# Attention stage: on-chip memory layout of the scale-row staging and context-weight buffers, and the step positions of the value-preparation pipeline

A Trainium2 kernel in raw Bass, reviewed for correctness before it was run.

## The reference

~~~python
import numpy as np
import jax
import jax.numpy as jnp
def _softmax(x, axis=-1):
    return jax.nn.softmax(x, axis=axis)
def _gelu(x):
    return jax.nn.gelu(x, approximate=True)
def _silu(x):
    return jax.nn.silu(x)
def _sigmoid(x):
    return jax.nn.sigmoid(x)
def _layernorm(x, axis=-1, eps=1e-05):
    m = jnp.mean(x, axis=axis, keepdims=True)
    v = jnp.var(x, axis=axis, keepdims=True)
    return (x - m) / jnp.sqrt(v + eps)
def _scatter_add(tgt, idx, src, axis=0):
    return tgt.at[idx].add(src)
def _segment_sum(src, seg, n):
    return jax.ops.segment_sum(src, seg, n)
kernel_name = 'mk_xattn_ffn_d2_seqx_r8_659a2a'
def setup_inputs(seed: int=0):
    np.random.seed(seed)
    _w = jnp.asarray
    def _rec_inputs():
        import jax
        import jax.numpy as jnp
        _rk = jax.random.key(seed)
        x = 7.22e-05 + 1 * jax.random.normal(jax.random.fold_in(_rk, 1), (16, 56, 256), jnp.float32)
        _lenS = 56 - jax.random.randint(jax.random.fold_in(_rk, 7), (16,), 0, max(1, 56 // 4) + 1, jnp.int32)
        _lenS2 = 1500 - jax.random.randint(jax.random.fold_in(_rk, 8), (16,), 0, max(1, 1500 // 4) + 1, jnp.int32)
        _ctx_2048P = jax.random.normal(jax.random.fold_in(_rk, 11), (16, 16, 256), jnp.float32)
        _ctx_2048c = jax.random.dirichlet(jax.random.fold_in(_rk, 511), 0.3 * jnp.ones((16,), jnp.float32), (16, 1500))
        _ctx_2048t = jnp.einsum('bsk,bkd->bsd', _ctx_2048c, _ctx_2048P)
        _ctx_2048t = _ctx_2048t * jax.lax.rsqrt(jnp.mean(jnp.square(_ctx_2048t)) + 1e-12) * 0.953939
        ctx_2048 = -0.000514642 + 1.00011 * (_ctx_2048t + 0.3 * jax.random.normal(jax.random.fold_in(_rk, 611), (16, 1500, 256), jnp.float32))
        return (x, ctx_2048)
    x, ctx_2048 = _rec_inputs()
    def _L0_xattn_setup():
        import jax, jax.numpy as jnp
        import numpy as np
        D_MODEL = 256
        NUM_HEADS = 16
        HEAD_DIM = D_MODEL // NUM_HEADS
        def _fq_sym(x, axis):
            s = jnp.max(jnp.abs(x), axis=axis, keepdims=True) / 127.0
            s = jnp.maximum(s, 1e-08)
            q = jnp.clip(jnp.round(x / s), -127.0, 127.0) * s
            return x + jax.lax.stop_gradient(q - x)
        def _fq_unsigned(x, axis):
            s = jnp.max(x, axis=axis, keepdims=True) / 255.0
            s = jnp.maximum(s, 1e-08)
            q = jnp.clip(jnp.round(x / s), 0.0, 255.0) * s
            return x + jax.lax.stop_gradient(q - x)
        key = jax.random.key(seed)
        ks = jax.random.split(key, 8)
        B, N, M, C = (2, 256, 64, D_MODEL)
        return {'x': jax.random.normal(ks[0], (B, N, C), jnp.float32), 'cond': jax.random.normal(ks[1], (B, M, C), jnp.float32), 'Wq': jax.random.normal(ks[2], (C, C), jnp.float32) * 0.02, 'bq': jnp.zeros((C,), jnp.float32), 'Wkv': jax.random.normal(ks[3], (C, 2 * C), jnp.float32) * 0.02, 'bkv': jnp.zeros((2 * C,), jnp.float32), 'Wp': jax.random.normal(ks[4], (C, C), jnp.float32) * 0.02, 'bp': jnp.zeros((C,), jnp.float32)}
    _L0_xattn_all = _L0_xattn_setup()
    _L0_xattn_in = {k: v for k, v in _L0_xattn_all.items() if k in ('Wq', 'bq', 'Wkv', 'bkv', 'Wp', 'bp')}
    del _L0_xattn_all
    def _L0_ffn_setup():
        import jax, jax.numpy as jnp
        import numpy as np
        HID = 256
        N_EXP = 32
        F_EXP = 96
        TOP_K = 6
        F_SH = 192
        B, S = (1, 128)
        key = jax.random.key(seed)
        ks = jax.random.split(key, 8)
        s = 0.02
        return {'hidden_states': jax.random.normal(ks[0], (B, S, HID), dtype=jnp.float32), 'gate_w': jax.random.normal(ks[1], (HID, N_EXP), dtype=jnp.float32) * s, 'wg': jax.random.normal(ks[2], (N_EXP, HID, F_EXP), dtype=jnp.float32) * s, 'wu': jax.random.normal(ks[3], (N_EXP, HID, F_EXP), dtype=jnp.float32) * s, 'wd': jax.random.normal(ks[4], (N_EXP, F_EXP, HID), dtype=jnp.float32) * s, 'sg': jax.random.normal(ks[5], (HID, F_SH), dtype=jnp.float32) * s, 'su': jax.random.normal(ks[6], (HID, F_SH), dtype=jnp.float32) * s, 'sd': jax.random.normal(ks[7], (F_SH, HID), dtype=jnp.float32) * s}
    _L0_ffn_all = _L0_ffn_setup()
    _L0_ffn_in = {k: v for k, v in _L0_ffn_all.items() if k in ('gate_w', 'wg', 'wu', 'wd', 'sg', 'su', 'sd')}
    del _L0_ffn_all
    def _L1_xattn_setup():
        import jax, jax.numpy as jnp
        import numpy as np
        from jax import lax
        LN_EPS = 1e-05
        key = jax.random.key(seed)
        ks = jax.random.split(key, 8)
        B, S, T, D = (4, 128, 256, 256)
        scale = 0.02
        return {'Z': jax.random.normal(ks[0], (B, S, D), dtype=jnp.float32), 'kv': jax.random.normal(ks[1], (B, T, D), dtype=jnp.float32), 'decay': jnp.float32(0.9), 'W_in': jax.random.normal(ks[2], (D, D), dtype=jnp.float32) * scale, 'b_in': jnp.zeros((D,), dtype=jnp.float32), 'W_out': jax.random.normal(ks[3], (D, D), dtype=jnp.float32) * scale, 'b_out': jnp.zeros((D,), dtype=jnp.float32), 'gamma': jnp.ones((D,), dtype=jnp.float32), 'beta': jnp.zeros((D,), dtype=jnp.float32)}
    _L1_xattn_all = _L1_xattn_setup()
    _L1_xattn_in = {k: v for k, v in _L1_xattn_all.items() if k in ('decay', 'W_in', 'b_in', 'W_out', 'b_out', 'gamma', 'beta')}
    del _L1_xattn_all
    def _L1_ffn_setup():
        import jax, jax.numpy as jnp
        import numpy as np
        H = 256
        I = 176
        E = 8
        K = 2
        B, S = (4, 256)
        def _moe(x, router_w, w1, w2):
            b, s, h = x.shape
            xf = x.reshape(-1, h)
            T = xf.shape[0]
            logits = xf @ router_w.T
            topk_vals, topk_idx = jax.lax.top_k(logits, K)
            topk_w = jax.nn.softmax(topk_vals, axis=-1)
            exp_id = topk_idx.reshape(-1)
            exp_w = topk_w.reshape(-1)
            order = jnp.argsort(exp_id)
            x_sorted = xf[order // K]
            counts = jnp.bincount(exp_id, length=E).astype(jnp.int32)
            y1 = jax.lax.ragged_dot(x_sorted, jnp.swapaxes(w1, 1, 2), counts)
            gate, up = jnp.split(y1, 2, axis=-1)
            y_act = jax.nn.silu(gate) * up
            y2 = jax.lax.ragged_dot(y_act, jnp.swapaxes(w2, 1, 2), counts)
            inv = jnp.argsort(order)
            y_pairs = y2[inv] * exp_w[:, None]
            y = y_pairs.reshape(T, K, h).sum(axis=1)
            return y.reshape(b, s, h)
        key = jax.random.key(seed)
        k1, k2, k3, k4 = jax.random.split(key, 4)
        x = jax.random.normal(k1, (B, S, H), dtype=jnp.float32)
        router_w = jax.random.normal(k2, (E, H), dtype=jnp.float32) * 0.02
        w1 = jax.random.normal(k3, (E, 2 * I, H), dtype=jnp.float32) * 0.02
        w2 = jax.random.normal(k4, (E, H, I), dtype=jnp.float32) * 0.02
        return {'x': x, 'router_w': router_w, 'w1': w1, 'w2': w2}
    _L1_ffn_all = _L1_ffn_setup()
    _L1_ffn_in = {k: v for k, v in _L1_ffn_all.items() if k in ('router_w', 'w1', 'w2')}
    del _L1_ffn_all
    return {'x': x, 'ctx_2048': ctx_2048, 'L0_xattn_Wq': _L0_xattn_in['Wq'], 'L0_xattn_bq': _L0_xattn_in['bq'], 'L0_xattn_Wkv': _L0_xattn_in['Wkv'], 'L0_xattn_bkv': _L0_xattn_in['bkv'], 'L0_xattn_Wp': _L0_xattn_in['Wp'], 'L0_xattn_bp': _L0_xattn_in['bp'], 'L0_ffn_gate_w': _L0_ffn_in['gate_w'], 'L0_ffn_wg': _L0_ffn_in['wg'], 'L0_ffn_wu': _L0_ffn_in['wu'], 'L0_ffn_wd': _L0_ffn_in['wd'], 'L0_ffn_sg': _L0_ffn_in['sg'], 'L0_ffn_su': _L0_ffn_in['su'], 'L0_ffn_sd': _L0_ffn_in['sd'], 'L1_xattn_decay': _L1_xattn_in['decay'], 'L1_xattn_W_in': _L1_xattn_in['W_in'], 'L1_xattn_b_in': _L1_xattn_in['b_in'], 'L1_xattn_W_out': _L1_xattn_in['W_out'], 'L1_xattn_b_out': _L1_xattn_in['b_out'], 'L1_xattn_gamma': _L1_xattn_in['gamma'], 'L1_xattn_beta': _L1_xattn_in['beta'], 'L1_ffn_router_w': _L1_ffn_in['router_w'], 'L1_ffn_w1': _L1_ffn_in['w1'], 'L1_ffn_w2': _L1_ffn_in['w2']}
def reference(x, ctx_2048, L0_xattn_Wq, L0_xattn_bq, L0_xattn_Wkv, L0_xattn_bkv, L0_xattn_Wp, L0_xattn_bp, L0_ffn_gate_w, L0_ffn_wg, L0_ffn_wu, L0_ffn_wd, L0_ffn_sg, L0_ffn_su, L0_ffn_sd, L1_xattn_decay, L1_xattn_W_in, L1_xattn_b_in, L1_xattn_W_out, L1_xattn_b_out, L1_xattn_gamma, L1_xattn_beta, L1_ffn_router_w, L1_ffn_w1, L1_ffn_w2):
    import jax
    import jax.numpy as jnp
    def _L0_xattn_ref(x, cond, Wq, bq, Wkv, bkv, Wp, bp):
        import jax, jax.numpy as jnp
        import numpy as np
        D_MODEL = 256
        NUM_HEADS = 16
        HEAD_DIM = D_MODEL // NUM_HEADS
        def _fq_sym(x, axis):
            s = jnp.max(jnp.abs(x), axis=axis, keepdims=True) / 127.0
            s = jnp.maximum(s, 1e-08)
            q = jnp.clip(jnp.round(x / s), -127.0, 127.0) * s
            return x + jax.lax.stop_gradient(q - x)
        def _fq_unsigned(x, axis):
            s = jnp.max(x, axis=axis, keepdims=True) / 255.0
            s = jnp.maximum(s, 1e-08)
            q = jnp.clip(jnp.round(x / s), 0.0, 255.0) * s
            return x + jax.lax.stop_gradient(q - x)
        B, N, C = x.shape
        H, hd = (NUM_HEADS, HEAD_DIM)
        q = (x @ Wq + bq).reshape(1, B * N, H, hd)
        kv = (cond @ Wkv + bkv).reshape(1, -1, 2, H, hd)
        k, v = (kv[:, :, 0], kv[:, :, 1])
        scale = 1.0 / np.sqrt(hd).astype(np.float32)
        q = jnp.transpose(q * scale, (0, 2, 1, 3))
        k = jnp.transpose(k, (0, 2, 1, 3))
        v = jnp.transpose(v, (0, 2, 1, 3))
        q = _fq_sym(q, axis=-1)
        k = _fq_sym(k, axis=-1)
        v = _fq_sym(v, axis=2)
        attn = jnp.einsum('bhqd,bhkd->bhqk', q, k)
        attn = jax.nn.softmax(attn.astype(jnp.float32), axis=-1)
        attn = _fq_unsigned(attn, axis=-1)
        out = jnp.einsum('bhqk,bhkd->bhqd', attn, v)
        out = jnp.transpose(out, (0, 2, 1, 3)).reshape(B, N, C)
        return out @ Wp + bp
    def _L0_ffn_ref(hidden_states, gate_w, wg, wu, wd, sg, su, sd):
        import jax, jax.numpy as jnp
        import numpy as np
        HID = 256
        N_EXP = 32
        F_EXP = 96
        TOP_K = 6
        F_SH = 192
        B, S = (1, 128)
        orig_shape = hidden_states.shape
        x = hidden_states.reshape(-1, HID)
        scores = jax.nn.sigmoid(x @ gate_w)
        topk_w, topk_i = jax.lax.top_k(scores, TOP_K)
        topk_w = topk_w / (jnp.sum(topk_w, axis=-1, keepdims=True) + 1e-20)
        combine = jnp.sum(jax.nn.one_hot(topk_i, N_EXP, dtype=topk_w.dtype) * topk_w[..., None], axis=1)
        g = jnp.einsum('td,edf->tef', x, wg)
        u = jnp.einsum('td,edf->tef', x, wu)
        act = jax.nn.silu(g) * u
        routed = jnp.einsum('tef,efd,te->td', act, wd, combine)
        routed = routed.reshape(orig_shape)
        shared = jax.nn.silu(hidden_states @ sg) * (hidden_states @ su) @ sd
        return routed + shared
    def _L1_xattn_ref(Z, kv, decay, W_in, b_in, W_out, b_out, gamma, beta):
        import jax, jax.numpy as jnp
        import numpy as np
        from jax import lax
        LN_EPS = 1e-05
        B, T, D = kv.shape
        K = jax.nn.sigmoid(decay)
        x = jnp.einsum('btd,ed->bte', kv, W_in) + b_in
        def scan_fn(s, xt):
            s = K * s + xt
            return (s, s)
        s0 = jnp.zeros((B, D), dtype=kv.dtype)
        _, states = lax.scan(scan_fn, s0, jnp.swapaxes(x, 0, 1))
        states = jnp.swapaxes(states, 0, 1)
        proj = jnp.einsum('btd,ed->bte', states, W_out) + b_out
        summary = jnp.mean(proj, axis=1, keepdims=True)
        y = Z + summary
        mu = jnp.mean(y, axis=-1, keepdims=True)
        var = jnp.mean((y - mu) ** 2, axis=-1, keepdims=True)
        return (y - mu) / jnp.sqrt(var + LN_EPS) * gamma + beta
    def _L1_ffn_ref(x, router_w, w1, w2):
        import jax, jax.numpy as jnp
        import numpy as np
        H = 256
        I = 176
        E = 8
        K = 2
        B, S = (4, 256)
        def _moe(x, router_w, w1, w2):
            b, s, h = x.shape
            xf = x.reshape(-1, h)
            T = xf.shape[0]
            logits = xf @ router_w.T
            topk_vals, topk_idx = jax.lax.top_k(logits, K)
            topk_w = jax.nn.softmax(topk_vals, axis=-1)
            exp_id = topk_idx.reshape(-1)
            exp_w = topk_w.reshape(-1)
            order = jnp.argsort(exp_id)
            x_sorted = xf[order // K]
            counts = jnp.bincount(exp_id, length=E).astype(jnp.int32)
            y1 = jax.lax.ragged_dot(x_sorted, jnp.swapaxes(w1, 1, 2), counts)
            gate, up = jnp.split(y1, 2, axis=-1)
            y_act = jax.nn.silu(gate) * up
            y2 = jax.lax.ragged_dot(y_act, jnp.swapaxes(w2, 1, 2), counts)
            inv = jnp.argsort(order)
            y_pairs = y2[inv] * exp_w[:, None]
            y = y_pairs.reshape(T, K, h).sum(axis=1)
            return y.reshape(b, s, h)
        return _moe(x, router_w, w1, w2)
    x = x + _L0_xattn_ref(_layernorm(x, axis=-1), ctx_2048, L0_xattn_Wq, L0_xattn_bq, L0_xattn_Wkv, L0_xattn_bkv, L0_xattn_Wp, L0_xattn_bp)
    x = x + _L0_ffn_ref(_layernorm(x, axis=-1), L0_ffn_gate_w, L0_ffn_wg, L0_ffn_wu, L0_ffn_wd, L0_ffn_sg, L0_ffn_su, L0_ffn_sd)
    x = x + _L1_xattn_ref(_layernorm(x, axis=-1), ctx_2048, L1_xattn_decay, L1_xattn_W_in, L1_xattn_b_in, L1_xattn_W_out, L1_xattn_b_out, L1_xattn_gamma, L1_xattn_beta)
    x = x + _L1_ffn_ref(_layernorm(x, axis=-1), L1_ffn_router_w, L1_ffn_w1, L1_ffn_w2)
    return x
_drawn_inputs = setup_inputs
def setup_inputs(seed=0):
    import zlib
    import numpy as np
    out = dict(_drawn_inputs(seed))
    spreads = {'L0_xattn_bq': (0.0, 0.8),
     'L0_xattn_bkv': (0.0, 0.1),
     'L0_xattn_bp': (0.0, 0.1),
     'L1_xattn_b_in': (0.0, 0.1),
     'L1_xattn_b_out': (0.0, 0.1),
     'L1_xattn_gamma': (1.0, 0.2),
     'L1_xattn_beta': (0.0, 0.1)}
    factors = {'L0_xattn_Wq': 8.0,
     'L0_xattn_Wkv': 4.404,
     'L0_ffn_gate_w': 8.0,
     'L0_ffn_wg': 8.0,
     'L0_ffn_wu': 8.0,
     'L0_ffn_wd': 8.0,
     'L0_ffn_sg': 3.97,
     'L0_ffn_su': 3.897,
     'L0_ffn_sd': 3.911,
     'L1_ffn_router_w': 8.0,
     'L1_ffn_w1': 8.0,
     'L1_ffn_w2': 8.0}
    for name, (base, spread) in spreads.items():
        noise = np.random.default_rng([zlib.crc32(name.encode()), seed]).standard_normal(out[name].shape)
        drawn = base * np.exp(spread * noise) if base else spread * noise
        out[name] = jnp.asarray(drawn.astype(out[name].dtype))
    for name, factor in factors.items():
        out[name] = (out[name] * factor).astype(out[name].dtype)
    return out
~~~

## The kernel before

This version failed with a data race:

~~~text
RaceCondition: Single-core race (core 0)
WRITE(t_rows_sb) without proper synchronization with prior op WRITE(decay) which is Activation instruction #194, but this WRITE is only synchronized with Activation instructions through #193.
Prior Instruction I-9360 : ACT Activation out=[dt.float32@decay_set:[[1, 128], [1, 1]]] in=[dt.float32@decay_set:[[1, 128], [1, 1]], 0, 1, 0] func=ActivationFunctionType.Sigmoid  update:S[decay_ready]++1
Current Instruction I-9362 : ACT Activation out=[dt.bfloat16@t_rows_sb_set:[[9000, 128], [1, 1000]]] in=[dt.bfloat16@ps_sweep2_0_set:[[1024, 128], [128, 8], [1, 125]], 0, 1, 0] func=ActivationFunctionType.Copy  update:S[t_wrote]++1
~~~

Parts that the change does not touch are left out, as marked.

~~~python
import math
from contextlib import ExitStack
import concourse.bass as bass
from concourse import mybir
BATCH, SEQ, DIM = 16, 56, 256
TOK = BATCH * SEQ
LCTX = 1500
NKEY = BATCH * LCTX
HEADS, HDIM = 16, 16
P = 128
NC = DIM // P
TT = 2 * SEQ
NTT = TOK // TT
HALF = TOK // 2
TPH = HALF // TT
KT = 125
GEN = 4
NGEN = NKEY // (KT * GEN)
GK = KT * GEN
VGEN = 2 * GEN
CT = 24
CK = CT * KT
NCH = NKEY // CK
QB = P
NQB = TOK // QB
SB = 500
NPIECE = CK // SB
PARTS = 3
HROWS = PARTS * HDIM
QROWS = HDIM + HROWS
SROWS = 6
MROWS = SROWS + HROWS
ROWS1 = 64
QUAD = 32
ONES_ROW = KT
WIDE = HDIM + 1
# ... lines 37 to 40 left out
BANK = 512
ROUND = 12582912.0
HALFWORD = 8388608.0 + 25600.0
OFFSET = 1024.0
QMAX = 127.0
EPS = 1e-5
LOG255 = math.log(255.0)
TINY = 1e-8
def build(nc, t):
    f32, bf16, f16 = mybir.dt.float32, mybir.dt.bfloat16, mybir.dt.float16
    ALU, ACT, AX = mybir.AluOpType, mybir.ActivationFunctionType, mybir.AxisListType
# ... lines 52 to 54 left out
    def semaphore(name):
        return stages[-1].enter_context(nc.semaphore(name))
# ... lines 57 to 62 left out
    def two(name):
        return [semaphore(f"{name}{u}") for u in range(2)]
    def sbuf(st, name, shape, dt=f32):
        return st.enter_context(nc.sbuf_tensor(name, shape, dt))
    def psum(st, name, shape, dt=f32):
        return st.enter_context(nc.psum_tensor(name, shape, dt))
    def scratch(name, shape, dt):
        return nc.dram_tensor(name, shape, dt, kind="Internal").ap()
    dve_wrote, pool_wrote, pe_wrote = semaphore("dve_wrote"), semaphore("pool_wrote"), semaphore("pe_wrote")
# ... lines 72 to 80 left out
    NROWS = HEADS * QROWS
# ... lines 82 to 102 left out
    def constants():
        ident_ready, ident_b_ready, x_landed = semaphore("ident_ready"), semaphore("ident_b_ready"), semaphore("x_landed")
# ... lines 105 to 121 left out
    class LayerNorm:
        def __init__(self, st, x, h, tag):
# ... lines 124 to 127 left out
            self.var_ready, self.std_ready = semaphore("var_ready" + tag), semaphore("std_ready" + tag)
        def on_dve(self):
# ... lines 130 to 134 left out
            dve_done(last)
            dve.tensor_scalar(self.std[:, :], self.mv[:, :, 1], EPS, None, ALU.add).then_inc(self.var_ready, 1)
            dve.wait_ge(self.std_ready, 1).then_inc(self.std_ready, -1)
            dve_done(dve.reciprocal(self.std[:, :], self.std[:, :]))
# ... lines 139 to 161 left out
    def queries():
# ... lines 163 to 176 left out
        wq_landed, bq_landed, q_stored = semaphore("wq_landed"), semaphore("bq_landed"), semaphore("q_stored")
        h_ready, h_turned, hT_ready, q_ready = (
            semaphore(n) for n in ("hq_ready", "hq_turned", "hTq_ready", "q_ready"))
        parts_ready, pair_turned, pair_copied = (semaphore(n) for n in ("q_parts_ready", "q_turned", "q_copied"))
        rows_ready, scale_ready = semaphore("q_rows_ready"), semaphore("q_scale_ready")
        norm = LayerNorm(st, resid, h, "q")
        NPAIR = NROWS // P
# ... lines 184 to 210 left out
        def dve_program():
# ... lines 212 to 221 left out
            def per_group(x):
                return x[:, :].rearrange("p (g o) -> p g o", o=1).to_broadcast([TT, groups, HDIM])
            dve_done(dve.tensor_scalar(flat, flat, 1.0 / math.sqrt(HDIM), None, ALU.mult))
            dve_done(dve.tensor_reduce(amax[:, :], xg, axis=AX.X, op=ALU.max, apply_absolute_value=True))
            dve_done(dve.tensor_scalar(scale[:, :], amax[:, :], 1.0 / QMAX, TINY, ALU.mult, ALU.max))
# ... lines 227 to 263 left out
    NBLK = NROWS // P
    def keys_and_values():
# ... lines 266 to 281 left out
        wkv_landed, bkv_landed = semaphore("wkv_landed"), semaphore("bkv_landed")
        cx_ld, cx_free = two("cx_ld"), two("cx_free")
        kv_ready, kv_bank_free = semaphore("kv_ready"), semaphore("kv_bank_free")
        v_ready, v_out = semaphore("v_ready"), two("v_out")
        kr_ready, kq_ready, kq_free = semaphore("kr_ready"), semaphore("kq_ready"), semaphore("kq_free")
        high_ready, rest_ready = semaphore("high_ready"), semaphore("rest_ready")
        parts_free = semaphore("parts_free")
        mid_ready, low_ready = semaphore("mid_ready"), semaphore("low_ready")
        rows_ready, rows_free = semaphore("rows_ready"), semaphore("rows_free")
# ... lines 291 to 388 left out
            dve.wait_ge(bkv_landed, 16).then_inc(bkv_landed, -16)
            dve_done(dve.memset(v_amax[:, :], 0.0))
            dve.sem_inc(kv_bank_free, GEN)
            over_steps(dve, step)
            dve.wait_ge(kq_free, 2).then_inc(kq_free, -2)
            dve.wait_ge(parts_free, 2).then_inc(parts_free, -2)
        def pool_program():
            def step(n, g, s, load, more, before):
                u = s % 2
                q4, r4 = by_head(kq[u]), by_head(rest[u])
                pool.wait_ge(kr_ready, 1).then_inc(kr_ready, -1)
                pool.tensor_copy(k_scale[:, :, bass.ds(n * GEN, GEN)].rearrange("p h t -> p t h"),
                                 scales[u][:, :].rearrange("p (t h) -> p t h", t=GEN))
                pool_done(pool.tensor_tensor(q4, ints(u), per_head(scales[u]), ALU.mult))
                pool.sem_inc(kq_ready, 1)
                inv, left = (x[:, :].rearrange("p (t h) -> p t h", t=GEN) for x in (amax[u], t_rest))
                high, mid, low = (t_parts[:, i, :, bass.ds(n * GEN, GEN)].rearrange("p h t -> p t h")
                                  for i in range(PARTS))
                pool_done(pool.tensor_copy(high, inv))
                pool_done(pool.tensor_tensor(left, inv, high, ALU.subtract))
                pool_done(pool.tensor_copy(mid, left))
                pool.tensor_tensor(low, left, mid, ALU.subtract)
                pool.sem_inc(kq_free, 1)
                pool.wait_ge(high_ready, 1).then_inc(high_ready, -1)
                pool.tensor_tensor(r4, q4, part(0, u), ALU.subtract).then_inc(rest_ready, 1)
                pool.wait_ge(mid_ready, 1).then_inc(mid_ready, -1)
                pool.tensor_tensor(part(2, u), r4, part(1, u), ALU.subtract).then_inc(low_ready, 1)
            pool.sem_inc(kq_free, 2)
            over_steps(pool, step)
        def act_program():
            def store_rows(n, u):
                act.wait_ge(rows_ready, 1).then_inc(rows_ready, -1)
                act.sem_inc(parts_free, 1)
                act.wait_ge(rows_out[u], 16).then_inc(rows_out[u], -16)
                act.activation(rows[u][:, :, :].rearrange("p b (t k) -> p (b t) k", k=KT),
                               pst[:, :, :, :].rearrange("p b t k -> p (b t) k")[:, :, 0:KT], ACT.Copy)\
                   .then_inc(rows_copied, 1)
                act.wait_ge(rows_copied, 1).then_inc(rows_copied, -1)
                act.sem_inc(rows_free, 1)
                act.dma_start(k_rows.rearrange("(b p) n -> p b n", p=P)[:, :, bass.ds(n * GK, GK)],
                              rows[u][:, :, :]).then_inc(rows_out[u], 16)
            def step(n, g, s, load, more, before):
                u = s % 2
                act.wait_ge(kq_ready, 1).then_inc(kq_ready, -1)
                act.activation(part(0, u), by_head(kq[u]), ACT.Copy).then_inc(high_ready, 1)
                act.wait_ge(rest_ready, 1).then_inc(rest_ready, -1)
                act.activation(part(1, u), by_head(rest[u]), ACT.Copy).then_inc(mid_ready, 1)
                if before:
                    store_rows(n - 1, 1 - u)
            rows_copied = semaphore("rows_copied")
            for u in range(2):
                act.sem_inc(rows_out[u], 16)
            act.sem_inc(rows_free, 1)
            act.sem_inc(parts_free, 2)
            over_steps(act, step)
            store_rows(NGEN - 1, 1)
            for u in range(2):
                act.wait_ge(rows_out[u], 16).then_inc(rows_out[u], -16)
        sp_program()
        pe_program()
        dve_program()
        pool_program()
        act_program()
        st.close()
    stage(keys_and_values)
    SLOTS = 8
    LAG = 5
    QUART = HALF // 2
    START = 2
    UNITS = NQB * NPIECE
    WHOLE, SUMMED = SLOTS + 1, SLOTS + 6
    VCOLS = CT * HDIM // 2
    def attention():
        st = ExitStack()
        k1 = [sbuf(st, f"k1_{u}", [ROWS1 + HROWS, CK], bf16) for u in range(2)]
        k2 = [sbuf(st, f"k2_{u}", [MROWS, CK + P - KT], bf16) for u in range(2)]
        q1 = [sbuf(st, f"q1_{u}", [ROWS1 + HROWS, TOK], bf16) for u in range(2)]
        q2 = [sbuf(st, f"q2_{u}", [MROWS, TOK], bf16) for u in range(2)]
        sk = [sbuf(st, f"sk{u}", [KT, CT]) for u in range(2)]
        vt = [sbuf(st, f"vt{u}", [KT, CT, HDIM], f16) for u in range(2)]
        vr = sbuf(st, "vr", [KT, CT, HDIM])
        v_all = sbuf(st, "v_all", [KT, DIM])
        less = sbuf(st, "less", [KT, QUAD], f16)
        zt = [sbuf(st, f"zt{u}", [P, CT, WIDE]) for u in range(2)]
        e = [sbuf(st, f"e{i}", [P, 2, HALF]) for i in range(SLOTS)]
        r = [sbuf(st, f"r{i}", [KT, 2, HALF]) for i in range(SLOTS)]
        fold = sbuf(st, "fold", [P, 2 * QUAD])
        zeros = sbuf(st, "zeros", [KT, HALF], bf16)
        sq = sbuf(st, "sq", [QB, NQB, HEADS])
        unit_max = sbuf(st, "unit_max", [QB, NQB, NCH * NPIECE])
        run_max = sbuf(st, "run_max", [QB, NQB])
        shift = sbuf(st, "shift", [QB, NQB])
        shift_parts = sbuf(st, "shift_parts", [QB, NQB, SROWS], bf16)
        av = sbuf(st, "av", [P, HALF])
        inv_z = sbuf(st, "inv_z", [TT, TPH, 2])
        head_out = sbuf(st, "head_out", [TT, NTT, HDIM])
        s1st = ExitStack()
        TB = HEADS * NKEY // KT // P
        t_rows_sb = sbuf(s1st, "t_rows_sb", [P, PARTS, TB, KT], bf16)
        s1st.close()
        decay = sbuf(st, "decay", [P, 1])
        keep = sbuf(st, "keep", [P, LCTX])
        ones_c = sbuf(st, "ones_c", [P, LCTX])
        weight = sbuf(st, "weight", [P, LCTX])
        wsum = sbuf(st, "wsum", [P, 1])
        cb = [sbuf(st, f"cb{u}", [P, NC, LCTX]) for u in range(2)]
        prod = sbuf(st, "prod", [P, LCTX])
        csum = sbuf(st, "csum", [P, NC])
        ctx_sum = sbuf(st, "ctx_sum", [P, NC, BATCH])
        w_in = sbuf(st, "w_in", [P, NC, DIM])
        w_out = sbuf(st, "w_out", [P, NC, DIM])
        b_in = sbuf(st, "b_in", [P, NC])
        b_out = sbuf(st, "b_out", [BATCH, DIM])
        mean = sbuf(st, "mean_state", [P, NC, BATCH])
        ps1 = [psum(st, f"ps_sweep1_{i}", [P, BANK]) for i in range(4)]
        ps2 = [psum(st, f"ps_sweep2_{i}", [P, BANK]) for i in range(3)]
        psav = psum(st, "ps_av", [P, BANK])
        ps_t = [x[:, :].bitcast(bf16).rearrange("p (i k) -> p i k", k=P) for x in ps2]
        vr_ld, vr_free, v_all_ready, v_inv_ready, less_ready = (
            semaphore(n) for n in ("vr_ld", "vr_free", "v_all_ready", "v_inv_ready", "less_ready"))
        vt_ready, vs_ready, zt_ready = semaphore("vt_ready"), semaphore("vs_ready"), semaphore("zt_ready")
        t_turned, t_copied, t_stored = semaphore("t_turned"), semaphore("t_copied"), semaphore("t_stored")
        k1_ld, k1_free, k2_ld, k2_free, sk_ld, v_free, q1_ld, q1_free, q2_ld, q2_free, cb_ld, cb_free = (
            two(n) for n in ("k1_ld", "k1_free", "k2_ld", "k2_free", "sk_ld", "v_free",
                             "q1_ld", "q1_free", "q2_ld", "q2_free", "cb_ld", "cb_free"))
        e_wrote = semaphore("e_wrote")
        s2_ready, s1_ready, s1_free, head_stored = (
            semaphore(n) for n in ("s2_ready", "s1_ready", "s1_free", "head_stored"))
        e_ready, e_free, r_ready, r_free = (semaphore(n) for n in ("e_ready", "e_free", "r_ready", "r_free"))
        ones_ready, decay_landed, decay_ready = (semaphore(n) for n in ("ones_ready", "decay_landed", "decay_ready"))
        shift_ready, shift_turned, q2_ready = (semaphore(n) for n in ("shift_ready", "shift_turned", "q2_ready"))
        sums_done, av_ready, av_turned, out_ready = (
            semaphore(n) for n in ("sums_done", "av_ready", "av_turned", "out_ready"))
        bias_landed, w_landed, sq_landed = semaphore("bias_landed"), semaphore("w_landed"), semaphore("sq_landed")
        b_in_ready, x_sum_ready, mean_ready, proj_ready = (
            semaphore(n) for n in ("b_in_ready", "x_sum_ready", "mean_ready", "proj_ready"))
        fold_ready = semaphore("fold_ready")
        class Turn:
            def __init__(self):
                self.used = 0
            def next(self):
                self.used += 1
                return ps1[self.used % 4]
        def pieces(i, at, end):
            return 0 if i < at else min(UNITS, -(-UNITS * (i + 1 - at) // (end - at)))
        def span_of(second, head_start, last):
            return START if head_start and second else 0, CT - (LAG + 1 if last else 0)
        def over_chunks(eng, chunk):
            chunk(0, 0, True, False)
            with eng.Fori(0, (NCH - 2) // 2) as jj:
                for u in (1, 0):
                    chunk(jj * 2 + 2 - u, u, False, False)
            chunk(NCH - 1, 1, False, True)
        def over_heads(eng, head):
            head(0, None, None, 0)
            head(1, 0, None, 1)
            with eng.Fori(0, (HEADS - 2) // 2) as hd:
                for y in range(2):
                    head(hd * 2 + 2 + y, hd * 2 + 1 + y, hd * 2 + y, y)
            head(None, HEADS - 1, HEADS - 2, 0)
        def sp_program():
            def load_queries(h, y):
                sp.wait_ge(q1_free[y], 1).then_inc(q1_free[y], -1)
                for i in range(PARTS):
                    lo = ROWS1 + i * HDIM
                    sp.dma_start(q1[y][lo:lo + HDIM, :], q_rows[bass.ds(h * QROWS, HDIM), :]).then_inc(q1_ld[y], 16)
            def load_scaled_queries(h, y):
                sp.wait_ge(q2_free[y], 1).then_inc(q2_free[y], -1)
                sp.dma_start(q2[y][SROWS:MROWS, :], q_rows[bass.ds(h * QROWS + HDIM, HROWS), :])\
                  .then_inc(q2_ld[y], 16)
            def load_first(h, j, u):
# ... lines 560 to 582 left out
            def head(h1, h2, finished, y):
                def chunk(j, u, head_start, last):
                    if h1 is not None:
                        load_first(h1, j, u)
                    if h2 is not None:
                        load_second(h2, j, u)
                        load_values(h2, j)
                    if h1 is not None and head_start:
                        load_queries(h1, y)
                        load_scaled_queries(h1, y)
                    if h1 is None:
                        load_context(j * 2, 0)
                        load_context(j * 2 + 1, 1)
                if h2 is not None and finished is None:
                    sp.wait_ge(t_stored, 16 * SROWS * TB // 8).then_inc(t_stored, -16 * SROWS * TB // 8)
                over_chunks(sp, chunk)
            sp.dma_start(decay[:, :], bcast(t["L1_xattn_decay"], P)).then_inc(decay_landed, 16)
            sp.dma_start(sq[:, :, :], q_scale.rearrange("(b p) h -> p b h", p=QB)).then_inc(sq_landed, 16)
            over_heads(sp, head)
# ... lines 602 to 612 left out
        def pe_program():
            turn = Turn()
            def exponentials(i, g, u, y, last):
                pe.wait_ge(e_wrote, 1).then_inc(e_wrote, -1)
                if g == 1:
                    pe.sem_inc(e_ready, 1)
                if g == 1 and i == CT - 1:
                    pe.sem_inc(k2_free[u], 1)
                    if last:
# ... lines 622 to 635 left out
            def sums(i, u, part, head_end=False):
# ... lines 637 to 641 left out
                for s in range(2):
                    words = r[(i + s) % SLOTS][:, :, :].bitcast(f16)
                    for g in range(2):
                        c = (2 * s + g) * QUAD
# ... lines 646 to 649 left out
                for s in range(2):
                    for g in range(2):
                        c = (2 * s + g) * QUAD
                        last = pe.matmul(psav[c:c + WIDE, lo:hi], zt[u][0:ONES_ROW + 1, i + s, :],
                                         e[(i + s) % SLOTS][0:ONES_ROW + 1, g, lo:hi],
                                         start=False, stop=False, skip_group_check=True, tile_position=(0, c))
                if head_end:
# ... lines 657 to 698 left out
            def head(h1, h2, finished, y):
                first, second = h1 is not None, h2 is not None
                def step_sums(i, u, head_start):
                    at = i - LAG - (1 - i % 2)
                    if not second:
                        return
                    if head_start and i == LAG:
                        if finished is not None:
                            pe.wait_ge(av_ready, 1).then_inc(av_ready, -1)
                        clear_sums()
                    if at >= 0:
                        sums(at, u, 1 - i % 2)
                    elif not head_start or finished is not None:
                        sums(at + CT, 1 - u, 1 - i % 2, head_end=head_start and i == LAG - 1)
                def chunk(j, u, head_start, last):
                    n = 0
                    at, end = span_of(second, head_start, last)
                    if first and head_start:
                        pe.wait_ge(q1_ld[y], 48).then_inc(q1_ld[y], -48)
                    if second and head_start:
                        pe.wait_ge(q2_ld[1 - y], 16).then_inc(q2_ld[1 - y], -16)
                        pe.wait_ge(q2_ready, 1).then_inc(q2_ready, -1)
                    if second:
                        pe.wait_ge(k2_ld[u], 64).then_inc(k2_ld[u], -64)
                    for i in range(CT):
# ... lines 724 to 727 left out
                        for g in range(2):
                            if second:
                                w = i - 1 - (g == 0)
                                if w >= 0:
                                    exponentials(w, 1 - g, u, 1 - y, last)
                                elif not head_start:
                                    exponentials(w + CT, 1 - g, 1 - u, 1 - y, False)
                                elif finished is not None:
                                    exponentials(w + CT, 1 - g, 1 - u, y, True)
                                score(i, g, u, 1 - y)
                            if g == 0:
                                step_sums(i, u, head_start)
                            if n < todo and (g == 0 or i == CT - 1 or i % 4 == 3):
                                piece(n, u, y)
                                n += 1
                        while n < todo:
                            piece(n, u, y)
                            n += 1
                        if i == LAG and second and head_start and finished is not None:
                            turn_sums()
                        if first and last and i == CT - 2:
                            shift_rows()
                        if i == SUMMED and (last if not second else first or not last):
                            sum_values(1 - u)
                        if not second and head_start and i % 2 == 0 and i // 2 < TB * PARTS // 8:
                            turn_t_rows(i // 2)
                over_chunks(pe, chunk)
                if not second:
                    pe.wait_ge(t_copied, 3).then_inc(t_copied, -3)
            pe.wait_ge(fold_ready, 1).then_inc(fold_ready, -1)
# ... lines 758 to 763 left out
            for i in (CT - 4, CT - 2):
                for part in range(2):
                    sums(i, 1, part, head_end=(i == CT - 2 and part == 1))
            pe.wait_ge(av_ready, 1).then_inc(av_ready, -1)
            turn_sums()
# ... lines 769 to 781 left out
        def act_program():
            def scores(i, u, v_used):
                if i == 0:
                    act.wait_ge(sk_ld[u], 16).then_inc(sk_ld[u], -16)
                if i % 2 == 0:
                    act.wait_ge(e_free, 2).then_inc(e_free, -2)
                    if v_used and i == SLOTS - 2:
                        act.sem_inc(v_free[1 - u], 1)
                for g in range(2):
                    act.wait_ge(s2_ready, 1).then_inc(s2_ready, -1)
                    act.activation(e[i % SLOTS][0:KT, g, :], ps2[(2 * i + g) % 3][0:KT, 0:HALF], ACT.Exp,
                                   scale=sk[u][:, i:i + 1]).then_inc(e_wrote, 1)
            def copy_t_rows(n):
# ... lines 795 to 809 left out
            def head(h1, h2, finished, y):
                def chunk(j, u, head_start, last):
                    if h2 is None:
                        return
                    for i in range(CT):
                        scores(i, u, not head_start or finished is not None)
                        if head_start and finished is not None:
                            if i == LAG - 1:
                                copy_sums()
                            if i == LAG + 3:
                                store_head(finished)
                if h2 is None:
                    for n in range(TB * PARTS // 8):
                        copy_t_rows(n)
                over_chunks(act, chunk)
            t_wrote = semaphore("t_wrote")
            act.wait_ge(decay_landed, 16).then_inc(decay_landed, -16)
            act.activation(decay[:, :], decay[:, :], ACT.Sigmoid).then_inc(decay_ready, 1)
            over_heads(act, head)
            copy_sums()
            store_head(HEADS - 1)
            act.wait_ge(head_stored, 16).then_inc(head_stored, -16)
            act.wait_ge(e_free, SLOTS).then_inc(e_free, -SLOTS)
            for u in range(2):
                act.wait_ge(v_free[u], 1).then_inc(v_free[u], -1)
        def dve_program():
# ... lines 836 to 882 left out
            def weights():
                dve_done(dve.memset(ones_c[:, :], 1.0))
                dve.wait_ge(decay_ready, 1).then_inc(decay_ready, -1)
                dve_done(dve.tensor_scalar(keep[:, :], ones_c[:, :], decay[:, 0:1], None, ALU.mult))
                dve_done(dve.tensor_tensor_scan(weight[:, :], keep[:, :], ones_c[:, :], 0.0, ALU.mult, ALU.add))
                dve_done(dve.tensor_reduce(wsum[:, :], weight[:, :], axis=AX.X, op=ALU.add))
# ... lines 889 to 911 left out
                dve.sem_inc(cb_free[u], 1)
                dve_done(dve.tensor_copy(ctx_sum[:, :, bass.ds(b, 1)], csum[:, :].rearrange("p (c o) -> p c o", o=1)))
            def head(h1, h2, finished, y):
                first, second = h1 is not None, h2 is not None
                def chunk(j, u, head_start, last):
                    n = 0
                    at, end = span_of(second, head_start, last)
                    for i in range(CT):
                        while first and n < pieces(i, at, end):
                            piece(n, u, j, y, last)
                            n += 1
                        if i == LAG and second and head_start and finished is not None:
                            head_result()
                        if first and last and i == end - 1:
                            shifts(h1)
                        if first and last and i == CT - 2:
                            shift_rows(y)
                        if i == SUMMED and (last if not second else first or not last):
                            value_sums(1 - u)
                        if not second and last and i == 0:
                            value_scales()
                    if not first and head_start:
                        weights()
                    if not first:
                        weigh_context(j * 2, 0)
                        weigh_context(j * 2 + 1, 1)
                over_chunks(dve, chunk)
            for u in range(2):
                dve.sem_inc(k1_free[u], 1)
                dve.sem_inc(k2_free[u], 1)
                dve.sem_inc(q1_free[u], 1)
                dve.sem_inc(q2_free[u], 1)
                dve.sem_inc(cb_free[u], 1)
            dve.sem_inc(s1_free, 4)
            dve.sem_inc(e_free, SLOTS)
            dve.sem_inc(r_free, SLOTS)
            dve.sem_inc(head_stored, 16)
            dve.tensor_tensor(fold[:, :], ident[:, 0:2 * QUAD], ident[:, 2 * QUAD:], ALU.add).then_inc(fold_ready, 1)
            dve.wait_ge(sq_landed, 16).then_inc(sq_landed, -16)
            over_heads(dve, head)
            head_result()
            dve.wait_ge(bias_landed, 32).then_inc(bias_landed, -32)
            dve.tensor_scalar(b_in[:, :], b_in[:, :], wsum[:, 0:1], None, ALU.mult).then_inc(b_in_ready, 1)
            dve.wait_ge(x_sum_ready, 1).then_inc(x_sum_ready, -1)
            for m in range(NC):
                last = dve.tensor_scalar(mean[:, m, :], ps1[0][:, m * BATCH:(m + 1) * BATCH], b_in[:, m:m + 1], 1.0 / LCTX,
                                         ALU.add, ALU.mult)
            last.then_inc(mean_ready, 1)
            dve.wait_ge(proj_ready, 1).then_inc(proj_ready, -1)
            dve_done(dve.tensor_tensor(summary[:, :], ps1[1][0:BATCH, 0:DIM], b_out[:, :], ALU.add))
        def pool_program():
            def rounded(i):
                pool.wait_ge(e_ready, 1).then_inc(e_ready, -1)
                if i % 2 == 0:
                    pool.wait_ge(r_free, 2).then_inc(r_free, -2)
                pool.tensor_scalar(r[i % SLOTS][:, :, :], e[i % SLOTS][0:KT, :, :], 1.0, HALFWORD, ALU.mult, ALU.add)\
                    .then_inc(r_ready, 1)
            def scaled_values(h):
                pool.wait_ge(vr_ld, 16).then_inc(vr_ld, -16)
                pool_done(pool.tensor_tensor(vr[:, :, :], vr[:, :, :],
                                             v_inv[:, bass.ds(h * HDIM, HDIM)].rearrange("p (o d) -> p o d", o=1)
                                             .to_broadcast([KT, CT, HDIM]), ALU.mult))
            def whole_values(u):
                pool.wait_ge(v_free[u], 1).then_inc(v_free[u], -1)
                pool_done(pool.tensor_scalar(vt[u][:, :, :], vr[:, :, :], ROUND, ROUND, ALU.add, ALU.subtract))
                pool.sem_inc(vt_ready, 1)
                pool.sem_inc(vr_free, 1)
            def chunk(u, h):
                for i in range(CT):
                    rounded(i)
                    if h is not None and i == 2:
                        scaled_values(h)
                    if h is not None and i == WHOLE:
                        whole_values(1 - u)
            pool.memset(less[:, 0:QUAD - 3], 0.0)
            pool.memset(less[:, QUAD - 2:], 0.0)
            pool.memset(less[:, QUAD - 3:QUAD - 2], -1.0).then_inc(less_ready, 1)
            pool_done(pool.memset(zeros[:, :], 0.0))
            for u in range(2):
                pool_done(pool.memset(k2[u][:, CK:], 0.0))
                pool_done(pool.memset(zt[u][:, :, :], 0.0))
                pool_done(pool.memset(zt[u][:, :, HDIM:], 1.0))
                pool_done(pool.affine_select(out=zt[u][:, :, HDIM:], in_=zt[u][:, :, HDIM:], compare_op=ALU.is_ge,
                                             fill=0.0, base=KT - 1, pattern=[[0, CT]], channel_multiplier=-1))
            for i in range(SLOTS):
                pool_done(pool.memset(e[i][3 * QUAD:, :, :], OFFSET))
            pool.sem_inc(ones_ready, 1)
            pool.partition_all_reduce(v_all[:, :], v_amax[:, :], KT, bass.bass_isa.ReduceOp.absmax)\
                .then_inc(v_all_ready, 1)
            for u in range(2):
                pool.sem_inc(v_free[u], 1)
            pool.sem_inc(vr_free, 1)
            pool.wait_ge(v_inv_ready, 1).then_inc(v_inv_ready, -1)
            scaled_values(0)
            whole_values(0)
            with pool.Fori(0, HEADS - 1) as h:
                with pool.Fori(0, (NCH - 2) // 2):
                    for u in range(2):
                        chunk(u, h)
                chunk(0, h)
                chunk(1, h + 1)
            with pool.Fori(0, (NCH - 2) // 2):
                for u in range(2):
                    chunk(u, HEADS - 1)
            chunk(0, HEADS - 1)
            chunk(1, None)
            pool.wait_ge(vr_free, 1).then_inc(vr_free, -1)
            pool.wait_ge(r_free, SLOTS).then_inc(r_free, -SLOTS)
        sp_program()
        pe_program()
        act_program()
        dve_program()
        pool_program()
        st.close()
    stage(attention)
    def experts(st, tag, hT, comb, acc, n_exp, f, w_gu, w_dn):
        gu_w = [sbuf(st, f"gu_w{tag}{u}", [P, NC, 2 * f]) for u in range(2)]
        dn_w = [sbuf(st, f"dn_w{tag}{u}", [f, DIM]) for u in range(2)]
        gate = sbuf(st, "gate" + tag, [f, 2, HALF])
        hid = [sbuf(st, f"hid{tag}{u}", [f, 2, HALF]) for u in range(2)]
        cw = sbuf(st, "cw" + tag, [TT, NTT, 1])
        psg = psum(st, "ps_gate" + tag, [f, 2, BANK])
        psu = psum(st, "ps_up" + tag, [f, 2, BANK])
        psd = psum(st, "ps_down" + tag, [TT, NTT, DIM])
        gu_ld, gu_free, dn_ld, dn_free = (two(n + tag) for n in ("gu_ld", "gu_free", "dn_ld", "dn_free"))
        gu_ready, up_free, gate_ready, hid_ready, dn_ready, dn_read = (
            semaphore(n + tag) for n in ("gu_ready", "up_free", "gate_ready", "hid_ready", "dn_ready", "dn_read"))
        def over_experts(eng, step):
            with eng.Fori(0, (n_exp - 4) // 2) as i:
                for u in range(2):
                    step(i * 2 + u, u, 0)
            for left in (4, 3, 2, 1):
                step(n_exp - left, left % 2, left)
        def sp_program():
            def load_gu(x, u):
                sp.dma_start(gu_w[u][:, :, :].rearrange("p c n -> p (c n)"),
                             w_gu[bass.ds(x, 1), :, :].rearrange("e p n -> (e p) n")).then_inc(gu_ld[u], 16)
            def load_dn(x, u):
                sp.dma_start(dn_w[u][:, :], w_dn[bass.ds(x, 1), :, :].rearrange("e p n -> (e p) n"))\
                  .then_inc(dn_ld[u], 16)
            def step(x, u, left):
                if left != 1:
                    sp.wait_ge(gu_free[1 - u], 1).then_inc(gu_free[1 - u], -1)
                    if left not in (2, 3):
                        load_gu(x + 3, 1 - u)
                sp.wait_ge(dn_free[u], 1).then_inc(dn_free[u], -1)
                if left not in (1, 2):
                    load_dn(x + 2, u)
            for u in range(2):
# ... lines 1061 to 1089 left out
        def act_program():
# ... lines 1091 to 1093 left out
            hidden()
            over_experts(act, lambda x, u, left: hidden() if left != 1 else None)
        def dve_program():
            def hidden(u):
# ... lines 1098 to 1139 left out
    def first_block():
# ... lines 1141 to 1155 left out
        w_landed, bp_landed, attn_landed = semaphore("w0_landed"), semaphore("bp_landed"), semaphore("attn_landed")
        a_ready, a_turned, aT_ready, a_proj = (semaphore(n) for n in ("a_ready", "a_turned", "aT_ready", "a_proj"))
        h_ready, h_turned, hT_ready, gated = (semaphore(n) for n in ("h0_ready", "h0_turned", "hT0_ready", "gated0"))
        pad_ready, score_ready = semaphore("pad_ready"), semaphore("score_ready")
# ... lines 1160 to 1179 left out
        def dve_program():
# ... lines 1181 to 1196 left out
            dve_done(dve.tensor_reduce(total[:, :], mask[:, :, :], axis=AX.X, op=ALU.add))
            dve_done(dve.tensor_scalar(total[:, :], total[:, :], 1e-20, None, ALU.add))
            dve_done(dve.reciprocal(total[:, :], total[:, :]))
            dve_done(dve.tensor_tensor(comb[:, :, 0:N_EXP0], mask[:, :, :], per_token(total, N_EXP0), ALU.mult))
# ... lines 1201 to 1210 left out
    def second_block():
# ... lines 1212 to 1230 left out
        rw_landed, gb_landed, sel_ready, summed = (
            semaphore(n) for n in ("rw_landed", "gb_landed", "sel_ready", "summed"))
        h_ready, h_turned, hT_ready, routed = (semaphore(n) for n in ("h1_ready", "h1_turned", "hT1_ready", "routed"))
        diff_ready, exp_ready = semaphore("diff_ready"), semaphore("exp_ready")
# ... lines 1235 to 1295 left out
    out_stored = semaphore("out_stored")
# ... lines 1297 to 1299 left out
def kernel(**inputs):
# ... lines 1301 to 1332 left out
    t = {n: nc.dram_tensor("in_" + n, v.shape, f32, kind="ExternalInput").ap() for n, v in arrays.items()}
    t["out"] = nc.dram_tensor("out_0", (TOK, DIM), f32, kind="ExternalOutput").ap()
# ... lines 1335 to 1338 left out
~~~

## The change

The staging buffer `t_rows_sb` is used only while head 0 runs its first sweep, so its bytes are reused for the context-weighting buffers that only the last pass needs. `decay` is loaded and put through the sigmoid at the start of the stage, so it now has its own bytes below the reused region. The change also moves GpSimd's scaling of the next chunk's values from step 2 to step 6, when the load has had longer to arrive. The value sums on TensorE and VectorE move from step 14 to step 13.

~~~diff
--- before.py
+++ after.py
@@ -455,9 +455,9 @@
     LAG = 5
     QUART = HALF // 2
     START = 2
     UNITS = NQB * NPIECE
-    WHOLE, SUMMED = SLOTS + 1, SLOTS + 6
+    WHOLE, SUMMED = SLOTS + 1, SLOTS + 5
     VCOLS = CT * HDIM // 2
     def attention():
         st = ExitStack()
         k1 = [sbuf(st, f"k1_{u}", [ROWS1 + HROWS, CK], bf16) for u in range(2)]
@@ -481,13 +481,13 @@
         shift_parts = sbuf(st, "shift_parts", [QB, NQB, SROWS], bf16)
         av = sbuf(st, "av", [P, HALF])
         inv_z = sbuf(st, "inv_z", [TT, TPH, 2])
         head_out = sbuf(st, "head_out", [TT, NTT, HDIM])
+        decay = sbuf(st, "decay", [P, 1])
         s1st = ExitStack()
         TB = HEADS * NKEY // KT // P
         t_rows_sb = sbuf(s1st, "t_rows_sb", [P, PARTS, TB, KT], bf16)
         s1st.close()
-        decay = sbuf(st, "decay", [P, 1])
         keep = sbuf(st, "keep", [P, LCTX])
         ones_c = sbuf(st, "ones_c", [P, LCTX])
         weight = sbuf(st, "weight", [P, LCTX])
         wsum = sbuf(st, "wsum", [P, 1])
@@ -978,9 +978,9 @@
                 pool.sem_inc(vr_free, 1)
             def chunk(u, h):
                 for i in range(CT):
                     rounded(i)
-                    if h is not None and i == 2:
+                    if h is not None and i == SLOTS - 2:
                         scaled_values(h)
                     if h is not None and i == WHOLE:
                         whole_values(1 - u)
             pool.memset(less[:, 0:QUAD - 3], 0.0)
~~~

## The check

The check is the build for the chip, then a run in the instruction-level simulator with its race detector on. The run must end, and the outputs must be finite and agree with the reference within bounds. The ways it can end:

A. it passes
B. a data race: two accesses to the same memory (SBUF, PSUM or DRAM) that nothing orders, a PSUM bank conflict among them
C. a semaphore race: a wait that different increments can meet, or an increment or clear that is not ordered with a wait and can change what the wait sees
D. deadlock or hang: instructions wait on each other for ever, whether the build finds the cycle, the simulator stops, or the run times out
E. NaN or inf turns up in an output or on the way
F. wrong values: finite, but they differ from the reference by more than the check allows
G. a read of memory that was never written or still holds another tile's data, or an access out of bounds
H. the build refuses the kernel: no space, an operand or instruction that the hardware rules do not allow, or a check of the builder such as low-precision accumulation
I. the chip stops the program with an error

## The review, before the run

**Overlay (highest risk).** TB = 16·24000/125/128 = 24, so `t_rows_sb` takes 3·24·125·2 = 18000 bytes per partition. It is freed by `s1st.close()` before `keep`, `ones_c` and `weight` are allocated. These are 6000 bytes each, so together they cover it exactly, or with room to spare if the allocator pads.
- `decay` is now allocated before `t_rows_sb` and stays live. The ScalarE write-after-write against the sigmoid is therefore gone.
- `cb`, `w_in`, `b_in` and the other loaded buffers lie beyond the 18000 bytes. Early loads into them cannot touch the staging.

**Second use of those bytes.** `weights()` runs under `if not first and head_start`, in the pass with `h1=None`. Its first write is `dve.memset(ones_c[:, :], 1.0)`.
- It must follow the ScalarE copies into `t_rows_sb` and the DMAs that read it.
- SP waits `t_stored` for 16·6·24//8 = 288 before any second-sweep load. The decrement `-16 * SROWS * TB // 8` also evaluates to -288.
- SP then issues the k2 loads, TensorE waits `k2_ld`, and VectorE waits on TensorE results for many heads before `weights()`. The order is transitive and complete.
- `keep`, `ones_c` and `weight` are each written before they are read.

**Copies among themselves.** There are TB·PARTS//8 = 9 copies of 1000 elements into a row of 9000, so the slices are disjoint. The closing `pe.wait_ge(t_copied, 3)` protects the three `ps2` banks before scores use them.

**Later `scaled_values` (step 6).** It waits `vr_ld`, and it still precedes `whole_values` at WHOLE = 9 in the same trip.
- SP issues the next value load after `k1_free` and `k2_free` of the other buffer and after `vr_free`. TensorE releases that `k2_free` by step 1 of the current chunk, and the previous `whole_values` released `vr_free`.
- Increments and waits on `vr_free` and `vr_ld` do not change.

**Earlier `sum_values`/`value_sums` (step 13).** TensorE publishes `e_ready` for step 9 at its own step 11. `sums(8, u, 0)` at step 13 already needs `r[9]`.
- GpSimd then needs only `v_free[1-u]` to finish `whole_values`. ScalarE gives it at its step 6, once `sums(22, 1-u, 1)` has run at TensorE step 4. There is no cycle.
- `vt_ready` gets 1 + 15·8 + 7 = 128 increments, and the SUMMED condition gives 1 + 15·8 + 7 = 128 calls.
- The old `zt[1-u]` is last read at step 4, well before VectorE rewrites it.
- Both programs use the same SUMMED constant, after pieces and before `shifts` at step 17. Their PSUM turn order still agrees.

**Start-up.** `sum_values(0)` in head 0's last chunk needs `vr` from SP's pass (1, 0), chunk 0. That needs `t_stored`, `k1_free[0]` from chunk 6, and the initial `k2_free` and `vr_free`. All of these are reachable while chunk 7 runs.

**Last pass.** SP's context loads wait for VectorE's weighing of the previous chunk. Values for j+1 therefore wait on context j, which waits on weighing j-1. This can stall but cannot close a cycle.

**Space, shapes, numerics.** The total allocation is essentially unchanged and alignment is fine. The 125-column transposes sit in 128-column bf16 slots, so a pair write at the odd end lands in padding, consistent with the Trainium skill page "PSUM — Partial Sum Buffer". No arithmetic changed.

**Least trusted place.** The stage's tail deserves the least trust. `v_free[1]` receives 1 + 63 visible increments against 64 GpSimd waits, yet ScalarE finally waits on both `v_free[u]`. A closing increment must be in the omitted lines. The change does not touch it, but the earlier run stopped before reaching it. The t_rows store and its reload into k2 are also partly omitted and were not reached.

Chances: A 67%, B 11%, C 4%, D 7%, E 1%, F 5%, G 2%, H 2%, I 1%.

Forecast: A

## The result

The version deadlocked.

~~~text
DeadlockException: Deadlock detected!
simulate(): machine quiescent with 5 timeline(s) still parked — deadlock:
  core 0 I-11247: parked on SemWait { wait: SyncWait { sync_type: semaphore, id: 166, ant_name: Some("v_free1"), wait_mode: sem_ge_imm, wait_value: Some(1), wait_reg: None }, receive_overhead_ns: 4 }
  core 0 I-15766: parked on SemWait { wait: SyncWait { sync_type: semaphore, id: 97, ant_name: Some("barrier_Pool_Activation_PE_DVE_SP_release"), wait_mode: sem_ge_imm, wait_value: Some(1), wait_reg: None }, receive_overhead_ns: 12 }
  core 0 I-15768: parked on SemWait { wait: SyncWait { sync_type: semaphore, id: 97, ant_name: Some("barrier_Pool_Activation_PE_DVE_SP_release"), wait_mode: sem_ge_imm, wait_value: Some(1), wait_reg: None }, receive_overhead_ns: 11 }
  core 0 I-15770: parked on SemWait { wait: SyncWait { sync_type: semaphore, id: 97, ant_name: Some("barrier_Pool_Activation_PE_DVE_SP_release"), wait_mode: sem_ge_imm, wait_value: Some(1), wait_reg: None }, receive_overhead_ns: 0 }
  core 0 I-15772: parked on SemWait { wait: SyncWait { sync_type: semaphore, id: 96, ant_name: Some("barrier_Pool_Activation_PE_DVE_SP_gather"), wait_mode: sem_ge_imm, wait_value: Some(4), wait_reg: None }, receive_overhead_ns: 8 }
  The program has branches, so an instruction said to be still to come may never run.
  Core 0: ACT is stuck at I-11247 (EventSemaphore): v_free1 (Sem166) is 0 and must be >= 1. Everything found on this core that adds to it has run; ACT I-11047 (EventSemaphore, just before kernel.py:792) is the last in program order.
  Core 0: PE is stuck at I-15766 (EventSemaphore, just before kernel.py:149): barrier_Pool_Activation_PE_DVE_SP_release (Sem97) is 0 and must be >= 1. PL I-15773 (EventSemaphore) would add 4, but comes 1 instruction after I-15772, where PL is stuck; 4 more instructions would add to it.
  Core 0: SP is stuck at I-15770 (EventSemaphore, just before kernel.py:1161): barrier_Pool_Activation_PE_DVE_SP_release (Sem97) is 0 and must be >= 1. PL I-15773 (EventSemaphore) would add 4, but comes 1 instruction after I-15772, where PL is stuck; 4 more instructions would add to it.
  Core 0: DVE is stuck at I-15768 (EventSemaphore, just before kernel.py:1183): barrier_Pool_Activation_PE_DVE_SP_release (Sem97) is 0 and must be >= 1. PL I-15773 (EventSemaphore) would add 4, but comes 1 instruction after I-15772, where PL is stuck; 4 more instructions would add to it.
[cut]
~~~

## The repair

A later version passed the same check. Against the failing version:

~~~diff
--- before.py
+++ after.py
@@ -824,20 +824,19 @@
                 over_chunks(act, chunk)
             t_wrote = semaphore("t_wrote")
             act.wait_ge(decay_landed, 16).then_inc(decay_landed, -16)
             act.activation(decay[:, :], decay[:, :], ACT.Sigmoid).then_inc(decay_ready, 1)
             over_heads(act, head)
             copy_sums()
             store_head(HEADS - 1)
             act.wait_ge(head_stored, 16).then_inc(head_stored, -16)
             act.wait_ge(e_free, SLOTS).then_inc(e_free, -SLOTS)
-            for u in range(2):
-                act.wait_ge(v_free[u], 1).then_inc(v_free[u], -1)
+            act.wait_ge(v_free[0], 1).then_inc(v_free[0], -1)
         def dve_program():
             turn = Turn()
             def piece(n, u, j, y, last):
                 at, b = divmod(n, NQB)
                 ps = turn.next()
                 dve.wait_ge(s1_ready, 1).then_inc(s1_ready, -1)
                 top = dve.tensor_reduce(unit_max[:, b, bass.ds(j * NPIECE + at, 1)], ps[:, 0:SB], axis=AX.X,
                                         op=ALU.max)
                 if n < UNITS - 1:
~~~

## Why

**The fault.** The last loop of ScalarE's program in the attention stage waits once on both value-buffer semaphores: `act.wait_ge(v_free[u], 1).then_inc(v_free[u], -1)` under `for u in range(2):`. `v_free[0]` has one increment left over for that wait. `v_free[1]` has none.

**Increments.** GpSimd posts one to each at the start, with `pool.sem_inc(v_free[u], 1)`. Every other increment in the printed lines is ScalarE's `act.sem_inc(v_free[1 - u], 1)` inside `scores`, which runs once per chunk, at step SLOTS - 2 = 6, when `v_used` is true.
- NCH = 24000/3000 = 8 chunks per head, four with u = 0 and four with u = 1. Sixteen heads run the second sweep.
- Chunks with u = 1 post to `v_free[0]`: 16·4 = 64, plus the initial one, gives 65.
- Chunks with u = 0 post to `v_free[1]`. `not head_start or finished is not None` is false only for the first chunk of head 0, so the count is 64 - 1 = 63. With the initial one that gives 64.

**Waits by GpSimd, in `whole_values`.**
- `v_free[0]`: the opening `whole_values(0)`, 15·4 from the head loop and 3 in the last head, 64 in all. The last `chunk(1, None)` skips it.
- `v_free[1]`: 15·4 + 4 = 64.

This leaves 65 - 64 = 1 on `v_free[0]` and 64 - 64 = 0 on `v_free[1]`. Buffer 1's use in one chunk is released by ScalarE in the following chunk. The very last chunk has u = 1 and no chunk comes after it, so nothing releases buffer 1 a last time.

**How the message arises.** In ScalarE's code the final loop comes after `over_heads(act, head)`, `copy_sums()`, `store_head(HEADS - 1)` and the waits on `head_stored` and `e_free`. All of ScalarE's own increments come before it in the same program. It passes u = 0 and parks at u = 1 with "v_free1 (Sem166) is 0 and must be >= 1". No instruction that could still run holds the missing increment: the tool says everything that adds to it has run. The last such instruction is on ACT, just before kernel.py:792. Counting back from the marker for lines 795 to 809, that is the Exp activation in `scores`, three lines below the `sem_inc`.

GpSimd, TensorE, VectorE and SP had finished the stage and stood at a five-engine barrier. GpSimd's gather wait needs 4, and ScalarE's own arrival lies behind the wait it is stuck on. The other three wait for a release that GpSimd posts one instruction after its gather. Those four are consequences.

**Origin.** The change did not create this. Moving `decay`, SUMMED from 14 to 13 and `scaled_values` from step 2 to step 6 alter no `v_free` count. The race on `decay` stopped the earlier run near the start of ScalarE's program for this stage. With `decay` outside the reused bytes, that report did not return and the run reached the stage's end.

**The repair.** It replaces the loop by `act.wait_ge(v_free[0], 1).then_inc(v_free[0], -1)`. `v_free[0]` then ends at 65 - 64 - 1 = 0 and `v_free[1]` at 0. Every line of that diff belongs to the fix, and the later version passed. It is a cure: the deleted wait could never be met, so it ordered nothing. Posting one more `v_free[1]` after TensorE's final sums would also balance the count (not run).

**Not settled.** The left-out lines cannot be read. The printed counts alone give the value 0 that the tool reports, so no net contribution from them is needed. That the older version would have hung here too follows from equal counts, but was not run.

## On a chip

Yes: ScalarE would wait for an increment that no instruction issues, the other engines would stay at the barrier, and the execution would end in a timeout. This rests on the count in the code and on the Trainium skill's "Debugging Trainium Hangs", which lists unsatisfiable semaphore waits among the usual causes of kernel hangs; it was not run on a chip.

## The review in hindsight

The review found the place and had the right numbers: "`v_free[1]` receives 1 + 63 visible increments against 64 GpSimd waits, yet ScalarE finally waits on both `v_free[u]`." It also saw that the earlier run stopped before reaching that point.

The step that went wrong is the next sentence: "A closing increment must be in the omitted lines." That was assumed, and D was left at 7%. Nothing printed except the closing wait itself pointed to such an increment, and the left-out lines could not be read either way.

The printed code favoured the other reading. The same count for `v_free[0]`, which the review did not write down, gives 65 against 64 and exactly one left for the final wait. One semaphore closes on visible lines alone, so the protocol looks complete as printed. The asymmetry also has a visible cause: `act.sem_inc(v_free[1 - u], 1)` releases the previous chunk's buffer, and the last chunk, `chunk(NCH - 1, 1, False, True)`, has no successor to release buffer 1. Doing the same sum for both indices would have given good ground to rate D far higher.

The rest held up as far as this run went: the `decay` race did not return, and the moved steps raised no complaint before the stage's end.

## What to carry to other kernels

When a double-buffer's release is posted one trip late, the buffer of the last trip gets no release unless a closing one is posted, so without it a closing drain over both halves is usually wrong for one of them. Count total increments and waits for each index separately, with the skipped first trip and the closing waits included. After a fix for a fault that stopped a run early, recount the later code the run never reached, even where the change does not touch it. A printed shortage of one against a wait is evidence for a hang, and a hidden increment should not be assumed to cover it.
